# A change to a kernel

A Trainium2 kernel in raw Bass. Each change is traced through the code before it is run; then its result is given, and at the end why.

## The inputs

The reference program's inputs, by name, type and shape:

~~~text
L0_attn_a_hidden_states: float32 [2, 1024, 256]
L0_attn_a_Wq: float32 [256, 256]
L0_attn_a_bq: float32 [256]
L0_attn_a_Wk: float32 [256, 256]
L0_attn_a_bk: float32 [256]
L0_attn_a_Wv: float32 [256, 256]
L0_attn_a_bv: float32 [256]
L0_attn_a_Wo: float32 [256, 256]
L0_attn_a_bo: float32 [256]
L0_attn_b_wq: float32 [256, 256]
L0_attn_b_wk: float32 [256, 64]
L0_attn_b_wv: float32 [256, 64]
L0_attn_b_wo: float32 [256, 256]
L0_ffn_w_gate: float32 [256, 1024]
L0_ffn_w_up: float32 [256, 1024]
L0_ffn_w_down: float32 [1024, 256]
~~~

## The kernel

This version passes the check below. Parts that the changes do not touch are left out, as marked.

~~~python
from contextlib import ExitStack
import concourse.bass as bass
from concourse import mybir
F32 = mybir.dt.float32
BF16 = mybir.dt.bfloat16
ALU = mybir.AluOpType
ACT = mybir.ActivationFunctionType
AX = mybir.AxisListType
P = 128
BATCH, SEQ, D = 2, 1024, 256
TOKENS = BATCH * SEQ
TILES = TOKENS // P
BT = SEQ // P
DK = D // P
HEADS, HD = 32, 8
# ... lines 16 to 20 left out
INNER = 1024
BANK = 512
HALF = SEQ // BANK
GH = 4
GPB = HEADS // GH
GROUPS = BATCH * GPB
PARTS = 3
Q_PART = (0, 0, 1, 1, 0, 2)
K_PART = (0, 1, 0, 1, 2, 0)
ROWS = HD * len(Q_PART)
MROW = ROWS + 8
PAR = 64
UNITS = HALF * BT
# ... lines 34 to 39 stand in the diff
    return [(kind, kt + kind - qh * (BANK // P)) for kind in (0, 1)
            if kt + kind < BT and (kt + kind) // (BANK // P) == qh]
MASKED_UNITS = [u for u in range(UNITS) if masked_blocks(u)]
MPG = len(MASKED_UNITS)
def hybrid_kernel(nc, x_in, wq_a, bq_a, wk_a, bk_a, wv_a, bv_a, wo_a, bo_a,
                  wq_b, wk_b, wv_b, wo_b, w_gate, w_up, w_down, out):
    ctx = ExitStack()
    with ctx:
        def sb(name, shape, dt=F32):
            return ctx.enter_context(nc.sbuf_tensor(name, shape, dt))
        def sem(name):
            return ctx.enter_context(nc.semaphore(name))
# ... lines 52 to 58 left out
        ctx_rows = [dram(f"ctx_rows{a}", (GROUPS, GH, VW, SEQ), F32) for a in range(2)]
        inv_rows = [dram(f"inv_rows{a}", (BATCH, HEADS, SEQ), F32) for a in range(2)]
# ... lines 61 to 86 left out
        mres2 = sb("mres2", [P, HALF, CPH])
        nought = sb("nought", [P, HALF, CPH])
        mparts = sb("mparts", [P, HALF, 2, PARTS, CPH // 2], BF16)
# ... lines 90 to 131 stand in the diff
        x_loaded = [sem(f"x_loaded{b}") for b in range(BATCH)]
        w_loaded = [sem("wa_loaded"), sem("wb_loaded")]
        wf_loaded = sem("wf_loaded")
        bias_loaded = sem("bias_loaded")
        stacks_stored = sem("stacks_stored")
        max_loaded = [sem(f"max_stack_loaded{i}") for i in range(2)]
        st_loaded = [sem(f"stack_loaded{i}") for i in range(2)]
        mrow_stored = sem("mrow_stored")
        mrow_loaded = sem("mrow_loaded")
        ctx_stored = sem("ctx_stored")
        sums_loaded = sem("sums_loaded")
        inv_stored = sem("inv_stored")
        ctx_loaded = [sem(f"ctx_loaded{i}") for i in range(2)]
        out_stored = sem("out_stored")
        const_ready = sem("const_ready")
        area_set = sem("area_set")
        ln_stats, ln_mv, ln_sd, ln_rstd, ln_xn = (sem(s) for s in ("ln_stats", "ln_mv", "ln_sd", "ln_rstd", "ln_xn"))
        ln_tr, ln_evac = sem("ln_tr"), sem("ln_evac")
        proj_ready, hi_done, rest_done, mid_done, lo_done = (
            sem(s) for s in ("proj_ready", "hi_done", "rest_done", "mid_done", "lo_done"))
        v_ready, v_done = sem("v_ready"), sem("v_done")
        vaug_ready = sem("vaug_ready")
        max_ready, max_used = sem("max_ready"), sem("max_used")
        cols_ready, split_done, mparts_ready = sem("cols_ready"), sem("split_done"), sem("mparts_ready")
        mT_ready, mT_copied = sem("mT_ready"), sem("mT_copied")
        st_ready, exp_done, masked, pv_done, ctx_copied = (
# ... lines 158 to 164 stand in the diff
        QUARTERS = [
            [(0, 0, P), (0, 1, P), (1, 0, P), (1, 1, P)],
            [(0, 0, P), (0, 1, P), (1, 0, KV_HEADS * HD)],
        ]
        PCH = [2 * len(q) for q in QUARTERS]
        PBASE = [0, BATCH * PCH[0]]
        VCH = [BT // 2, 1]
        VBASE = [0, BATCH * VCH[0]]
        SD = 16 * len(Q_PART)
        NQ = [len(q) for q in QUARTERS]
        QBASE = [0, BATCH * NQ[0]]
        w_a = [[wqkvo[0], wqkvo[1], wqkvo[2], wqkvo[3]], [wqo_b[0], wkv_b[0], wkv_b[1], wqo_b[1]]]
        STACK_DMAS = 64
        def loads(G, buf):
            return STACK_DMAS // 2 * (G - buf) + STACK_DMAS
        block = ctx.enter_context(nc.Block())
        @block.sync
        def _(sp):
            for b in range(BATCH):
# ... lines 184 to 198 left out
            def store_stacks(a, b):
                for j, (w, m, rows) in enumerate(QUARTERS[a]):
                    n = QBASE[a] + b * NQ[a] + j
                    sp.wait_ge(lo_done, PBASE[a] + b * PCH[a] + 2 * j + 2)
                    for blk, part in enumerate((Q_PART, K_PART)[w]):
                        if a == 1 and w == 1:
                            dst = k_stacks_b[b * GPB:(b + 1) * GPB, blk * HD:(blk + 1) * HD, :]
                        else:
                            stacks = ((q_stacks, k_stacks), (q_stacks_b, None))[a][w]
                            g0 = b * GPB + m * (P // HD // GH)
                            dst = stacks[g0:g0 + P // HD // GH, :, blk * HD:(blk + 1) * HD, :]
                        sp.dma_start(dst, parts[0:rows, n % 2, part, :]).then_inc(stacks_stored, 16)
            def load_stack(a, g, buf, q, keys, done):
                for par in range(2):
                    lo = PAR * par
                    qs = (q_stacks, q_stacks_b)[a]
                    sp.dma_start(q[lo:lo + ROWS, buf, par::2, :],
# ... lines 216 to 225 left out
            def load_st_stack(a, g, buf):
                if not isinstance(g, int) or g >= 2 or a:
                    sp.wait_ge(st_ready, GH * UNITS * (GROUPS * a + g - 1))
                load_stack(a, g, buf, q_st, k_st, st_loaded[buf])
# ... lines 230 to 245 left out
            def group(a, g, buf, first=False, ahead=2):
                if ahead >= 2:
                    load_max_stack(a, g + 2, buf)
                if ahead >= 1:
                    load_st_stack(a, g + 1, 1 - buf)
                if not first:
                    store_ctx(a, g - 1, 1)
                move_max(a, g, buf, 1)
# ... lines 254 to 304 stand in the diff
            sp.wait_ge(out_stored, 16 * (TILES // 2))
        @block.tensor
        def _(pe):
            def norm_transpose(k, b):
                n = 2 * k + b
                for tp in range(BT // 2):
                    pe.wait_ge(ln_xn, BT * n + 2 * tp + 2)
                    if 4 * n + tp >= 2:
                        pe.wait_ge(ln_evac, 4 * n + tp - 1)
                    for t in range(2):
                        for d in range(DK):
                            mm = pe.transpose(psum[:, 6 + tp % 2, (t * DK + d) * P:(t * DK + d + 1) * P],
                                              xn[:, 2 * tp + t, d * P:(d + 1) * P], ident[:])
                    mm.then_inc(ln_tr, 1)
# ... lines 319 to 324 stand in the diff
                        if n >= 4:
                            pe.wait_ge(rest_done, n - 3)
                        for k in range(DK):
# ... lines 328 to 333 left out
                for v in range(VCH[a]):
                    n = VBASE[a] + b * VCH[a] + v
                    if n >= 2:
                        pe.wait_ge(v_done, n - 1)
                    for t in range(per):
                        tok = b * SEQ + (v * per + t) * P
                        for k in range(DK):
# ... lines 341 to 347 stand in the diff
                if c == 0:
# ... lines 349 to 356 left out
                else:
                    pieces, at = [], 0
                    while at < SEQ:
                        key = ((tile - 1) * P + at) % SEQ
# ... lines 361 to 370 stand in the diff
                if not isinstance(g, int) or n >= 1:
# ... lines 372 to 402 left out
            def group(a, g, buf, first=False, ahead=True):
                for u in range(UNITS):
                    if u == 3:
                        turn_max(a, g, 1)
                    if u == 11 and ahead:
                        turn_max(a, g + 1, 0)
                    scores(a, g, buf, u, 0)
# ... lines 410 to 437 stand in the diff
                    for w, base, done in ((wg, 0, gate_ready), (wu, 2, up_ready)):
                        if n >= 2:
                            pe.wait_ge(hid_done, n - 1)
                        for k in range(DK):
                            mm = pe.matmul(psum[:, base + r % 2, :], w[:, k, cols],
                                           xnT[:, k, c * BANK:(c + 1) * BANK], start=(k == 0), stop=(k == DK - 1))
                        mm.then_inc(done, 1)
            def down(f, c):
# ... lines 446 to 464 stand in the diff
                    max_scores(a, 0, 0, c)
# ... lines 466 to 468 left out
                with pe.Fori(0, (GROUPS - 2) // 2) as i:
                    group(a, 2 * i + 1, 1)
# ... lines 471 to 489 stand in the diff
                n = 2 * k + b
                act.wait_ge(ln_mv, n + 1)
                if n == 0:
                    act.wait_ge(const_ready, 1)
                act.activation(std[:], mv[:, :, 1], ACT.Sqrt, bias=eps[:]).then_inc(ln_sd, 1)
            def copy_transposed(k, b):
                n = 2 * k + b
                for tp in range(BT // 2):
                    act.wait_ge(ln_tr, 4 * n + tp + 1)
# ... lines 499 to 512 stand in the diff
                        dst = parts[0:rows, s % 2, 0, half * BANK:(half + 1) * BANK]
                        if a == 0:
                            act.activation(dst, psum[0:rows, n % 4, :], ACT.Identity,
                                           bias=bqk[:, w, m:m + 1]).then_inc(hi_done, 1)
# ... lines 517 to 526 stand in the diff
            def exps(a, g, u):
                G = GROUPS * a + g
                if not isinstance(g, int) or UNITS * G + u >= PRING:
                    act.wait_ge(pv_done, UNITS * G + u - PRING + 1)
# ... lines 531 to 540 left out
            def group(a, g, first=False):
                for u in range(UNITS):
                    exps(a, g, u)
                    if u == 0 and not first:
# ... lines 545 to 590 stand in the diff
                    ins = dve.bn_stats(stats[:, t, :], x[:, b * BT + t, :])
                ins.then_inc(ln_stats, 1)
# ... lines 593 to 604 left out
            def copy_v(a, b):
                for v in range(VCH[a]):
# ... lines 607 to 609 left out
                    if a == 0:
                        dve.tensor_tensor(
# ... lines 612 to 614 left out
                            ALU.add).then_inc(v_done, 1)
                    else:
# ... lines 617 to 632 stand in the diff
                            dve.wait_ge(lo_done, n - 1)
                        if a == 0:
                            dve.scalar_tensor_tensor(out=resid[0:rows, n % 2, :], in0=psum[0:rows, n % 4, :],
                                                     scalar=bqk[:, w, m:m + 1], in1=hi, op0=ALU.add,
                                                     op1=ALU.subtract).then_inc(rest_done, 1)
                        else:
# ... lines 639 to 653 stand in the diff
                G = GROUPS * a + g
                col = (head % 2) * (CPH // 2) + (head // 2) * (BT // HALF) + qt
# ... lines 656 to 678 left out
            def group(a, g, ahead=True):
                for u in range(UNITS):
                    if ahead:
                        maxima(a, g + 1, 2 * u)
                        maxima(a, g + 1, 2 * u + 1)
                    if u == 3:
# ... lines 685 to 764 stand in the diff
            pool.wait_ge(area_set, 1)
# ... lines 766 to 768 left out
# ... lines 769 to 785 stand in the diff
                else:
                    src = src.rearrange("p k (h d) -> p k h d", h=1).to_broadcast((P, BT, GH, HD))
                pool.tensor_copy(vaug[:, buf, :, :, 0:HD], src).then_inc(vaug_ready, 1)
# ... lines 789 to 821 left out
            def group(a, g, buf, ahead=True):
                for u in range(UNITS):
                    if a == 1 and u in MASKED_UNITS:
                        mask_probs(a, g, u)
                    if u == 1:
                        split_max(a, g, 1)
                    if u == 4 and ahead:
                        extend_v(a, g + 1, 1 - buf)
                    if u == 9 and ahead:
                        split_max(a, g + 1, 0)
# ... lines 832 to 836 left out
            pool.affine_select(out=band[:], in_=band[:], compare_op=ALU.is_gt, fill=0.0, base=WINDOW,
                               pattern=[[0, 2], [-1, 2 * P]], channel_multiplier=1).then_inc(area_set, 1)
            pool.wait_ge(area_set, 4)
            pool.memset(band[:, 0, 0:P], 0.0)
# ... lines 841 to 853 stand in the diff
                with pool.Fori(0, (GROUPS - 2) // 2) as i:
                    group(a, 2 * i + 1, 1)
# ... lines 856 to 872 left out
    for i, (shape, dtype) in enumerate(_OUTS):
# ... lines 874 to 878 left out
~~~

## The check

Each version is built for the chip and then run in the instruction-level simulator with its race detector on. The run must end, and the outputs must be finite and agree with the reference within bounds. A version can fail by a data race, a semaphore race, a deadlock, NaN or inf, wrong values, a read of memory that it has not written, or a refusal by the build. The simulator fills memory that was never written with NaN and refuses most reads of bytes that still belong to an earlier tile. The race detector takes semaphore waits and drains, with what follows from them, as order. Queue order serves between TensorE's matmuls and transposes, except in the row-tile case below; on another engine it does not order a compute instruction's write after an earlier compute instruction's read, whatever the distance. It also counts as data races, when nothing orders them, two engines on one PSUM bank and 32-partition quadrant, reads included; two matmuls from different row tiles of one tiling mode into one bank and quadrant; and two Pool instructions in which different Q7 cores both read or both write the same 16 partitions, the cores being counted from each operand's start partition. A wait on an engine's compute instruction covers its earlier compute instructions. Most reads of SBUF or PSUM bytes last written under another tensor's name are refused, padding included.

## Change 1, to the kernel above

~~~diff
--- before.py
+++ after.py
@@ -34,6 +34,8 @@
 CHUNKS = GH * BT
 CPH = CHUNKS // HALF
 PRING = 4
+AREA = 23552
+TWO_ONES = 1.0019378662109375
 VW = 32
 def masked_blocks(unit):
     qh, kt = divmod(unit, BT)
@@ -90,42 +92,44 @@
         mT = sb("mT", [CPH * PARTS, HALF, P], BF16)
         sums = sb("sums", [P, BATCH, 2 * P])
         isums = sb("isums", [P, BATCH, 2 * P])
-        area = sb("area", [P, 24576])
-        top = [0]
-        def carve(n_bytes, shape, dt):
-            size = 4 if dt == F32 else 2
+        area = sb("area", [P, AREA])
+        def carve(at, shape, dt):
             n = 1
-            for s in shape:
-                n *= s
-            a = top[0]
-            top[0] += n * size // 4
-            v = area[:, a:top[0]]
+            for size in shape:
+                n *= size
+            end = at + n * (4 if dt == F32 else 2) // 4
+            assert end <= AREA, end
+            v = area[:, at:end]
             if dt != F32:
                 v = v.bitcast(dt)
             names = "abcd"[:len(shape)]
             return v.rearrange("p (" + " ".join(names) + ") -> p " + " ".join(names),
-                               **{names[i]: shape[i] for i in range(len(shape))})
-        q_max, q_st = (carve(0, [2, GH, SEQ], BF16) for _ in range(2))
-        k_max, k_st = (carve(0, [2, GH // 2, SEQ], BF16) for _ in range(2))
-        vaug = carve(0, [2, BT, GH, VW], F32)
-        probs = carve(0, [PRING, GH, BANK], F32)
-        ctx_sb = carve(0, [HALF, BANK], F32)
-        parts = ctx_top = None
-        attention_top = top[0]
-        top[0] = attention_top - HALF * BANK - PRING * GH * BANK
-        parts = carve(0, [2, PARTS, SEQ], BF16)
-        resid = carve(0, [2, BANK], F32)
-        top[0] = attention_top - HALF * BANK - PRING * GH * BANK
-        ctxn = carve(0, [2, DK, BANK], F32)
-        inv = carve(0, [2, DK, BANK], F32)
-        top[0] = 0
-        hid = carve(0, [2, INNER // P, BANK], F32)
-        gated = carve(0, [2, BANK], F32)
-        mag = carve(0, [4, BANK], F32)
-        wins = carve(0, [6, BANK], BF16)
-        tally = carve(0, [4, BANK], BF16)
-        tally2 = carve(0, [4, BANK], BF16)
-        assert top[0] <= 24576 and attention_top <= 24576, (top[0], attention_top)
+                               **dict(zip(names, shape))), end
+        probs, at = carve(0, [PRING, GH, BANK], F32)
+        ctx_sb, at = carve(at, [HALF, BANK], F32)
+        ones_at = at
+        k_max, at = carve(at, [2, GH // 2, SEQ], BF16)
+        k_st, at = carve(at, [2, GH // 2, SEQ], BF16)
+        vaug_at = at
+        vaug, at = carve(at, [2, BT, GH, VW], F32)
+        q_st_at = at
+        q_st, at = carve(at, [2, GH, SEQ], BF16)
+        q_max_at = at
+        q_max, at = carve(at, [2, GH, SEQ], BF16)
+        q_max_end = at
+        hid, at = carve(0, [2, INNER // P, BANK], F32)
+        gated, at = carve(at, [2, BANK], F32)
+        mag, at = carve(at, [4, BANK], F32)
+        wins, at = carve(at, [6, BANK], BF16)
+        tally, at = carve(at, [4, BANK], BF16)
+        tally2, at = carve(at, [4, BANK], BF16)
+        assert at <= q_st_at
+        parts, at = carve(q_st_at, [2, PARTS, SEQ], BF16)
+        resid, at = carve(at, [2, BANK], F32)
+        assert at <= q_max_at
+        ctxn, at = carve(q_max_at, [2, DK, BANK], F32)
+        inv, at = carve(at, [2, DK, BANK], F32)
+        assert at <= q_max_end
         psum = ctx.enter_context(nc.psum_tensor("psum", [P, 8, BANK], F32))
         T_BANK = psum[:, 7, :].bitcast(BF16)
         PV_BANK = 6
@@ -158,7 +162,7 @@
             sem(s) for s in ("st_ready", "exp_done", "masked", "pv_done", "ctx_copied"))
         isums_ready, ctxn_ready, o_ready = sem("isums_ready"), sem("ctxn_ready"), sem("o_ready")
         turn_started, mask_started = sem("turn_started"), sem("mask_started")
-        x_biased, x_updated = sem("x_biased"), sem("x_updated")
+        x_biased, x_attended, x_fed = sem("x_biased"), sem("x_attended"), sem("x_fed")
         gate_ready, up_ready, silu_done, hid_done, mag_done, wins_done, tally_done, tally2_done, sparse_done, down_ready = (
             sem(s) for s in ("gate_ready", "up_ready", "silu_done", "hid_done", "mag_done", "wins_done",
                              "tally_done", "tally2_done", "sparse_done", "down_ready"))
@@ -254,51 +258,60 @@
                 store_ctx(a, g, 0)
                 if ahead >= 1:
                     move_max(a, g + 1, 1 - buf, 0)
+            def store_inverses(a, b):
+                sp.dma_start(sums[:, b, :],
+                             ctx_rows[a][b * GPB:(b + 1) * GPB, :, HD, :].rearrange(
+                                 "g i (s c) -> g i s c", c=2 * P)).then_inc(sums_loaded, 16)
+                sp.wait_ge(isums_ready, BATCH * a + b + 1)
+                sp.dma_start(inv_rows[a][b].rearrange("h (s c) -> h s c", c=2 * P),
+                             isums[:, b, :]).then_inc(inv_stored, 16)
+                sp.wait_ge(inv_stored, 16 * (BATCH * a + b + 1))
+            def load_ctx(a, b):
+                for c in (HALF * b, HALF * b + 1):
+                    qh = c % HALF
+                    if c >= 2:
+                        sp.wait_ge(o_ready, 8 * a + 2 * (c - 1))
+                    for m in range(DK):
+                        g0 = b * GPB + m * (GPB // DK)
+                        hs = HEADS // DK
+                        sp.dma_start(ctxn[:, c % 2, m, :],
+                                     ctx_rows[a][g0:g0 + GPB // DK, :, 0:HD, qh * BANK:(qh + 1) * BANK]
+                                     ).then_inc(ctx_loaded[c % 2], 16)
+                        sp.dma_start(inv[:, c % 2, m, :],
+                                     inv_rows[a][b, m * hs:(m + 1) * hs, qh * BANK:(qh + 1) * BANK].rearrange(
+                                         "h (o t) -> h o t", o=1).to_broadcast((hs, HD, BANK))
+                                     ).then_inc(ctx_loaded[c % 2], 16)
             for a in range(2):
                 store_stacks(a, 0)
                 sp.wait_ge(stacks_stored, SD * (QBASE[a] + NQ[a]))
-                sp.wait_ge(area_set, 5 + a)
+                sp.wait_ge(area_set, 5 + 2 * a)
                 load_max_stack(a, 0, 0)
-                load_st_stack(a, 0, 0)
                 load_max_stack(a, 1, 1)
                 store_stacks(a, 1)
                 sp.wait_ge(stacks_stored, SD * (QBASE[a] + BATCH * NQ[a]))
+                sp.wait_ge(area_set, 6 + 2 * a)
+                load_st_stack(a, 0, 0)
                 move_max(a, 0, 0, 0)
                 group(a, 0, 0, first=True)
-                with sp.Fori(0, (GROUPS - 4) // 2) as i:
+                with sp.Fori(0, GPB // 2) as i:
+                    group(a, 2 * i + 1, 1)
+                    group(a, 2 * i + 2, 0)
+                sp.wait_ge(ctx_stored, 16 * (HALF * (GROUPS * a + GPB) + 1))
+                store_inverses(a, 0)
+                with sp.Fori(GPB // 2, (GROUPS - 4) // 2) as i:
                     group(a, 2 * i + 1, 1)
                     group(a, 2 * i + 2, 0)
                 group(a, GROUPS - 3, 1)
                 group(a, GROUPS - 2, 0, ahead=1)
+                sp.wait_ge(max_ready, CHUNKS * GROUPS * (a + 1))
+                load_ctx(a, 0)
                 group(a, GROUPS - 1, 1, ahead=0)
                 store_ctx(a, GROUPS - 1, 1)
                 sp.wait_ge(ctx_stored, 16 * HALF * GROUPS * (a + 1))
-                for b in range(BATCH):
-                    sp.dma_start(sums[:, b, :],
-                                 ctx_rows[a][b * GPB:(b + 1) * GPB, :, HD, :].rearrange(
-                                     "g i (s c) -> g i s c", c=2 * P)).then_inc(sums_loaded, 16)
-                for b in range(BATCH):
-                    sp.wait_ge(isums_ready, BATCH * a + b + 1)
-                    sp.dma_start(inv_rows[a][b].rearrange("h (s c) -> h s c", c=2 * P),
-                                 isums[:, b, :]).then_inc(inv_stored, 16)
-                for c in range(BATCH * HALF):
-                    b, qh = divmod(c, HALF)
-                    if c == 0:
-                        sp.wait_ge(inv_stored, 16 * BATCH * (a + 1))
-                    if c >= 2:
-                        sp.wait_ge(o_ready, 8 * a + 2 * (c - 1))
-                    for m in range(DK):
-                        g0 = b * GPB + m * (GPB // DK)
-                        sp.dma_start(ctxn[:, c % 2, m, :],
-                                     ctx_rows[a][g0:g0 + GPB // DK, :, 0:HD, qh * BANK:(qh + 1) * BANK]
-                                     ).then_inc(ctx_loaded[c % 2], 16)
-                        hs = HEADS // DK
-                        sp.dma_start(inv[:, c % 2, m, :],
-                                     inv_rows[a][b, m * hs:(m + 1) * hs, qh * BANK:(qh + 1) * BANK].rearrange(
-                                         "h (o t) -> h o t", o=1).to_broadcast((hs, HD, BANK))
-                                     ).then_inc(ctx_loaded[c % 2], 16)
+                store_inverses(a, 1)
+                load_ctx(a, 1)
             for c in range(TILES // 2):
-                sp.wait_ge(x_updated, 8 * 3 + c + 1)
+                sp.wait_ge(x_fed, 8 + c + 1)
                 b, t = divmod(2 * c, BT)
                 sp.dma_start(out[b, t * P:(t + 2) * P, :].rearrange("(t p) d -> p t d", p=P),
                              x[:, 2 * c:2 * c + 2, :]).then_inc(out_stored, 16)
@@ -319,6 +332,8 @@
             def project(a, b):
                 pe.wait_ge(w_loaded[a], 64)
                 pe.wait_ge(ln_evac, 4 * (4 * a + b) + 4)
+                if a == 1:
+                    pe.wait_ge(hid_done, 8 * (3, 4)[b])
                 for j, (w, m, rows) in enumerate(QUARTERS[a]):
                     for half in range(HALF):
                         n = PBASE[a] + b * PCH[a] + 2 * j + half
@@ -341,7 +356,7 @@
                             mm = pe.matmul(psum[:, 4 + n % 2, t * width:(t + 1) * width], xnT[:, k, tok:tok + P],
                                            w_a[a][2][:, k, :], start=(k == 0), stop=(k == DK - 1))
                     mm.then_inc(v_ready, 1)
-            def max_scores(a, g, buf, c):
+            def max_scores(a, g, buf, c, split=False):
                 qh, r = divmod(c, CPH)
                 head, qt = divmod(r, BT // HALF)
                 tile, n = qh * (BT // HALF) + qt, CHUNKS * (GROUPS * a + g) + c
@@ -361,10 +376,17 @@
                         size = min(BANK - at % BANK, SEQ - key)
                         pieces.append((at, key, size))
                         at += size
-                for at, key, size in pieces:
-                    mm = pe.matmul(slot[:, at:at + size], q, keys[:, key:key + size], start=True, stop=True,
-                                   skip_group_check=True)
-                mm.then_inc(max_ready, 1)
+                def multiply(some):
+                    for at, key, size in some:
+                        mm = pe.matmul(slot[:, at:at + size], q, keys[:, key:key + size], start=True, stop=True,
+                                       skip_group_check=True)
+                    return mm
+                def rest():
+                    multiply([p for p in pieces if p[0] >= BANK]).then_inc(max_ready, 1)
+                multiply([p for p in pieces if p[0] < BANK])
+                if split:
+                    return rest
+                rest()
             def turn_max(a, g, qh):
                 n = HALF * (GROUPS * a + g) + qh
                 pe.wait_ge(mparts_ready, n + 1)
@@ -410,28 +432,32 @@
                     scores(a, g, buf, u, 1)
                     if ahead:
                         max_scores(a, g + 1, 1 - buf, 2 * u)
+                        second = max_scores(a, g + 1, 1 - buf, 2 * u + 1, split=True)
                     scores(a, g, buf, u, 2)
                     if ahead:
-                        max_scores(a, g + 1, 1 - buf, 2 * u + 1)
+                        second()
                     scores(a, g, buf, u, 3)
                     if u:
                         times_v(a, g, buf, u - 1)
                     elif not first:
                         times_v(a, g - 1, 1 - buf, UNITS - 1)
-            def project_out(a):
-                for c in range(BATCH * HALF):
+            def project_out(a, b):
+                for c in (HALF * b, HALF * b + 1):
                     pe.wait_ge(ctxn_ready, 4 * a + c + 1)
                     for pair in range(2):
-                        n = 8 * a + 2 * c + pair
-                        if n % 8 >= 2:
-                            pe.wait_ge(x_updated, 16 * a + n % 8 - 1)
+                        n = 2 * (c % HALF) + pair
+                        if n >= 2:
+                            pe.wait_ge(x_attended, 8 * a + 4 * b + n - 1)
                         for t in range(2):
                             tok = (2 * pair + t) * P
                             for m in range(DK):
-                                mm = pe.matmul(psum[:, pair, t * D:(t + 1) * D], ctxn[:, c % 2, m, tok:tok + P],
+                                mm = pe.matmul(psum[:, 6 + pair, t * D:(t + 1) * D], ctxn[:, c % 2, m, tok:tok + P],
                                                w_a[a][3][:, m, :], start=(m == 0), stop=(m == DK - 1))
                         mm.then_inc(o_ready, 1)
             def gate_up(f, c, h):
+                pe.wait_ge(ln_evac, 4 * (2 * (2 * f + 1) + c // HALF) + 4)
+                if f == 0 and c == 3 and h == 0:
+                    pe.wait_ge(rest_done, PBASE[1] + PCH[1])
                 for r in range(4):
                     n = 32 * f + 8 * c + 4 * h + r
                     cols = slice(h * 4 * P + r, (h + 1) * 4 * P, 4)
@@ -446,19 +472,16 @@
                 pe.wait_ge(sparse_done, 8 * f + 2 * c + 2)
                 for pair in range(2):
                     if c:
-                        pe.wait_ge(x_updated, 8 * (2 * f + 1) + 2 * (c - 1) + pair + 1)
+                        pe.wait_ge(x_fed, 8 * f + 2 * (c - 1) + pair + 1)
+                    if f == 0 and c == 2:
+                        pe.wait_ge(v_done, VBASE[1] + VCH[1])
                     for t in range(2):
                         tok = (2 * pair + t) * P
                         for i in range(INNER // P):
                             mm = pe.matmul(psum[:, 4 + pair, t * D:(t + 1) * D], hid[:, c % 2, i, tok:tok + P],
                                            wd[:, i, :], start=(i == 0), stop=(i == INNER // P - 1))
                     mm.then_inc(down_ready, 1)
-            pe.wait_ge(const_ready, 1)
-            for a in range(2):
-                for b in range(BATCH):
-                    norm_transpose(2 * a, b)
-                for b in range(BATCH):
-                    project(a, b)
+            def attend(a):
                 pe.wait_ge(rest_done, PBASE[a] + BATCH * PCH[a])
                 pe.wait_ge(v_done, VBASE[a] + BATCH * VCH[a])
                 for c in range(CHUNKS):
@@ -471,19 +494,37 @@
                     group(a, 2 * i + 2, 0)
                 group(a, GROUPS - 1, 1, ahead=False)
                 times_v(a, GROUPS - 1, 1, UNITS - 1)
-                project_out(a)
-                for b in range(BATCH):
-                    norm_transpose(2 * a + 1, b)
+            pe.wait_ge(const_ready, 1)
+            for b in range(BATCH):
+                norm_transpose(0, b)
+            for b in range(BATCH):
+                project(0, b)
+            for a in range(2):
+                attend(a)
+                project_out(a, 0)
+                norm_transpose(2 * a + 1, 0)
                 if a == 0:
                     pe.wait_ge(wf_loaded, 48)
-                for c in range(TOKENS // BANK):
-                    if c % HALF == 0:
-                        pe.wait_ge(ln_evac, 4 * (2 * (2 * a + 1) + c // HALF) + 4)
-                    gate_up(a, c, 0)
-                    if c:
-                        down(a, c - 1)
-                    gate_up(a, c, 1)
-                down(a, TOKENS // BANK - 1)
+                gate_up(a, 0, 0)
+                gate_up(a, 0, 1)
+                project_out(a, 1)
+                gate_up(a, 1, 0)
+                down(a, 0)
+                norm_transpose(2 * a + 1, 1)
+                gate_up(a, 1, 1)
+                gate_up(a, 2, 0)
+                down(a, 1)
+                gate_up(a, 2, 1)
+                if a == 0:
+                    norm_transpose(2, 0)
+                    project(1, 0)
+                gate_up(a, 3, 0)
+                down(a, 2)
+                gate_up(a, 3, 1)
+                down(a, 3)
+                if a == 0:
+                    norm_transpose(2, 1)
+                    project(1, 1)
         @block.scalar
         def _(act):
             def norm(k, b):
@@ -499,14 +540,12 @@
                     act.copy(xnT[:, :, (b * BT + 2 * tp) * P:(b * BT + 2 * tp + 2) * P].rearrange(
                         "p d (t c) -> p d t c", t=2),
                         psum[:, 6 + tp % 2, :].rearrange("p (t d c) -> p d t c", t=2, d=DK)).then_inc(ln_evac, 1)
-            def split(a):
-                total = BATCH * PCH[a]
-                for i in range(total + 1):
-                    if i < total:
-                        b, r = divmod(i, PCH[a])
-                        j, half = divmod(r, HALF)
+            def split(a, b):
+                for i in range(PCH[a] + 1):
+                    if i < PCH[a]:
+                        j, half = divmod(i, HALF)
                         w, m, rows = QUARTERS[a][j]
-                        n, s = PBASE[a] + i, QBASE[a] + b * NQ[a] + j
+                        n, s = PBASE[a] + b * PCH[a] + i, QBASE[a] + b * NQ[a] + j
                         if s >= 2 and half == 0:
                             act.wait_ge(stacks_stored, SD * (s - 1))
                         act.wait_ge(proj_ready, n + 1)
@@ -517,10 +556,9 @@
                         else:
                             act.copy(dst, psum[0:rows, n % 4, :]).then_inc(hi_done, 1)
                     if i:
-                        b, r = divmod(i - 1, PCH[a])
-                        j, half = divmod(r, HALF)
+                        j, half = divmod(i - 1, HALF)
                         w, m, rows = QUARTERS[a][j]
-                        n, s = PBASE[a] + i - 1, QBASE[a] + b * NQ[a] + j
+                        n, s = PBASE[a] + b * PCH[a] + i - 1, QBASE[a] + b * NQ[a] + j
                         act.wait_ge(rest_done, n + 1)
                         act.copy(parts[0:rows, s % 2, 1, half * BANK:(half + 1) * BANK],
                                  resid[0:rows, n % 2, :]).then_inc(mid_done, 1)
@@ -545,46 +583,65 @@
                         copy_ctx(a, g - 1, 1)
                     if u == BT:
                         copy_ctx(a, g, 0)
-            def feed_forward(f):
-                for c in range(TOKENS // BANK):
-                    for h in range(2):
-                        for r in range(5):
-                            n = 32 * f + 8 * c + 4 * h + r
-                            if r < 4:
-                                act.wait_ge(gate_ready, n + 1)
-                                if n >= 2:
-                                    act.wait_ge(hid_done, n - 1)
-                                act.activation(gated[:, r % 2, :], psum[:, r % 2, :], ACT.Silu).then_inc(silu_done, 1)
-                            if r:
-                                act.wait_ge(hid_done, n)
-                                if r == 1 and 8 * f + 2 * c + h:
-                                    act.wait_ge(wins_done, 3 * (8 * f + 2 * c + h))
-                                act.activation(mag[:, r - 1, :], hid[:, c % 2, 4 * h + r - 1, :],
-                                               ACT.Abs).then_inc(mag_done, 1)
-            act.wait_ge(bias_loaded, 64)
-            for a in range(2):
-                for b in range(BATCH):
-                    norm(2 * a, b)
-                    copy_transposed(2 * a, b)
-                split(a)
+            def silu_and_size(f, c, h):
+                for r in range(5):
+                    n = 32 * f + 8 * c + 4 * h + r
+                    if r < 4:
+                        act.wait_ge(gate_ready, n + 1)
+                        if n >= 2:
+                            act.wait_ge(hid_done, n - 1)
+                        act.activation(gated[:, r % 2, :], psum[:, r % 2, :], ACT.Silu).then_inc(silu_done, 1)
+                    if r:
+                        act.wait_ge(hid_done, n)
+                        if r == 1 and 8 * f + 2 * c + h:
+                            act.wait_ge(wins_done, 3 * (8 * f + 2 * c + h))
+                        act.activation(mag[:, r - 1, :], hid[:, c % 2, 4 * h + r - 1, :],
+                                       ACT.Abs).then_inc(mag_done, 1)
+            def attend(a):
                 group(a, 0, first=True)
                 with act.Fori(0, (GROUPS - 2) // 2) as i:
                     group(a, 2 * i + 1)
                     group(a, 2 * i + 2)
                 group(a, GROUPS - 1)
                 copy_ctx(a, GROUPS - 1, 1)
-                for b in range(BATCH):
-                    norm(2 * a + 1, b)
-                    copy_transposed(2 * a + 1, b)
-                feed_forward(a)
+            act.wait_ge(bias_loaded, 64)
+            for b in range(BATCH):
+                norm(0, b)
+                copy_transposed(0, b)
+            for b in range(BATCH):
+                split(0, b)
+            for a in range(2):
+                attend(a)
+                norm(2 * a + 1, 0)
+                copy_transposed(2 * a + 1, 0)
+                silu_and_size(a, 0, 0)
+                silu_and_size(a, 0, 1)
+                silu_and_size(a, 1, 0)
+                norm(2 * a + 1, 1)
+                copy_transposed(2 * a + 1, 1)
+                silu_and_size(a, 1, 1)
+                silu_and_size(a, 2, 0)
+                silu_and_size(a, 2, 1)
+                if a == 0:
+                    norm(2, 0)
+                    copy_transposed(2, 0)
+                    split(1, 0)
+                silu_and_size(a, 3, 0)
+                silu_and_size(a, 3, 1)
+                if a == 0:
+                    norm(2, 1)
+                    copy_transposed(2, 1)
+                    split(1, 1)
         @block.vector
         def _(dve):
             def norm(k, b):
                 n = 2 * k + b
                 if k == 0:
                     dve.wait_ge(x_loaded[b], 16)
+                elif k % 2:
+                    dve.wait_ge(x_attended, 8 * (k // 2) + 4 * (b + 1))
                 else:
-                    dve.wait_ge(x_updated, 8 * (k - 1) + 4 * (b + 1))
+                    dve.wait_ge(x_fed, 4 * (b + 1))
                 if n:
                     dve.wait_ge(ln_xn, BT * n)
                 for t in range(BT):
@@ -617,16 +674,12 @@
                         dve.tensor_copy(
                             vsb[:, b * GPB:(b + 1) * GPB, :, 0:HD].rearrange("p g k c -> p k g c"),
                             bank.rearrange("p (k g c) -> p k g c", k=BT, g=GPB)).then_inc(v_done, 1)
-            def split(a):
-                total = BATCH * PCH[a]
-                for i in range(total + 1):
-                    if i and i % PCH[a] == 0:
-                        copy_v(a, i // PCH[a] - 1)
-                    if i < total:
-                        b, r = divmod(i, PCH[a])
-                        j, half = divmod(r, HALF)
+            def split(a, b):
+                for i in range(PCH[a] + 1):
+                    if i < PCH[a]:
+                        j, half = divmod(i, HALF)
                         w, m, rows = QUARTERS[a][j]
-                        n, s = PBASE[a] + i, QBASE[a] + b * NQ[a] + j
+                        n, s = PBASE[a] + b * PCH[a] + i, QBASE[a] + b * NQ[a] + j
                         dve.wait_ge(hi_done, n + 1)
                         hi = parts[0:rows, s % 2, 0, half * BANK:(half + 1) * BANK]
                         if n >= 2:
@@ -639,15 +692,15 @@
                             dve.tensor_tensor(resid[0:rows, n % 2, :], psum[0:rows, n % 4, :], hi,
                                               ALU.subtract).then_inc(rest_done, 1)
                     if i:
-                        b, r = divmod(i - 1, PCH[a])
-                        j, half = divmod(r, HALF)
+                        j, half = divmod(i - 1, HALF)
                         w, m, rows = QUARTERS[a][j]
-                        n, s = PBASE[a] + i - 1, QBASE[a] + b * NQ[a] + j
+                        n, s = PBASE[a] + b * PCH[a] + i - 1, QBASE[a] + b * NQ[a] + j
                         dve.wait_ge(mid_done, n + 1)
                         dve.tensor_tensor(parts[0:rows, s % 2, 2, half * BANK:(half + 1) * BANK],
                                           resid[0:rows, n % 2, :],
                                           parts[0:rows, s % 2, 1, half * BANK:(half + 1) * BANK],
                                           ALU.subtract).then_inc(lo_done, 1)
+                copy_v(a, b)
             def maxima(a, g, c):
                 qh, r = divmod(c, CPH)
                 head, qt = divmod(r, BT // HALF)
@@ -685,80 +738,105 @@
                         copy_turned(a, g, 1)
                     if u == 11 and ahead:
                         copy_turned(a, g + 1, 0)
-            def project_out(a):
-                for b in range(BATCH):
-                    dve.wait_ge(sums_loaded, 16 * BATCH * (a + 1))
-                    dve.reciprocal(isums[:, b, :], sums[:, b, :]).then_inc(isums_ready, 1)
-                if a == 0:
-                    dve.wait_ge(x_biased, 1)
-                for c in range(BATCH * HALF):
-                    dve.wait_ge(ctx_loaded[c % 2], 64 * (2 * a + c // 2 + 1))
-                    dve.tensor_tensor(ctxn[:, c % 2], ctxn[:, c % 2], inv[:, c % 2], ALU.mult).then_inc(ctxn_ready, 1)
-                    for pair in range(2):
-                        n = 2 * c + pair
-                        dve.wait_ge(o_ready, 8 * a + n + 1)
-                        xs = x[:, 2 * n:2 * n + 2, :].rearrange("p t d -> p (t d)")
-                        dve.tensor_tensor(xs, psum[:, pair, :], xs, ALU.add).then_inc(x_updated, 1)
-            def feed_forward(f):
-                for c in range(TOKENS // BANK):
-                    for h in range(2):
-                        n0 = 8 * f + 2 * c + h
-                        if c >= 2 and h == 0:
-                            dve.wait_ge(down_ready, 8 * f + 2 * (c - 1))
-                        for r in range(4):
-                            n = 4 * n0 + r
-                            dve.wait_ge(up_ready, n + 1)
-                            dve.wait_ge(silu_done, n + 1)
-                            dve.tensor_tensor(hid[:, c % 2, 4 * h + r, :], psum[:, 2 + r % 2, :], gated[:, r % 2, :],
-                                              ALU.mult).then_inc(hid_done, 1)
-                        if h == 0 and c:
-                            add_down(f, c - 1)
-                        dve.wait_ge(mag_done, 4 * (n0 + 1))
-                        if n0:
-                            dve.wait_ge(tally2_done, 4 * n0)
-                        for lo, w0, w1 in ((0, 0, 3), (1, 3, 5), (2, 5, 6)):
-                            k = w1 - w0
-                            dve.tensor_tensor(wins[:, w0:w1, :], mag[:, lo:lo + 1, :].to_broadcast((P, k, BANK)),
-                                              mag[:, lo + 1:4, :], ALU.is_ge).then_inc(wins_done, 1)
-                        dve.wait_ge(wins_done, 3 * (n0 + 1))
-                        if n0:
-                            dve.wait_ge(sparse_done, n0)
-                        for r, (i, j, op) in enumerate(((0, 1, ALU.add), (3, 4, ALU.add), (5, 1, ALU.subtract),
-                                                        (2, 4, ALU.add))):
-                            dve.tensor_tensor(tally[:, r, :], wins[:, i, :], wins[:, j, :], op).then_inc(tally_done, 1)
-                        for r, (i, op) in enumerate(((2, ALU.add), (0, ALU.subtract), (3, ALU.subtract), (5, ALU.add))):
-                            dve.wait_ge(tally_done, 4 * n0 + r + 1)
-                            dve.tensor_tensor(tally2[:, r, :], tally[:, r, :], wins[:, i, :], op).then_inc(tally2_done, 1)
-                        for r, (need, op) in enumerate(((2.0, ALU.is_ge), (1.0, ALU.is_ge), (0.0, ALU.is_ge),
-                                                        (1.0, ALU.is_le))):
-                            dve.wait_ge(tally2_done, 4 * n0 + r + 1)
-                            ins = dve.scalar_tensor_tensor(out=hid[:, c % 2, 4 * h + r, :], in0=tally2[:, r, :], scalar=need,
-                                                           in1=hid[:, c % 2, 4 * h + r, :], op0=op, op1=ALU.mult)
-                        ins.then_inc(sparse_done, 1)
-                add_down(f, TOKENS // BANK - 1)
+            def invert_sums(a, b):
+                dve.wait_ge(sums_loaded, 16 * (BATCH * a + b + 1))
+                dve.reciprocal(isums[:, b, :], sums[:, b, :]).then_inc(isums_ready, 1)
+            def divide_ctx(a, c):
+                dve.wait_ge(ctx_loaded[c % 2], 64 * (2 * a + c // 2 + 1))
+                dve.tensor_tensor(ctxn[:, c % 2], ctxn[:, c % 2], inv[:, c % 2], ALU.mult).then_inc(ctxn_ready, 1)
+            def add_attention(a, c):
+                for pair in range(2):
+                    n = 2 * c + pair
+                    dve.wait_ge(o_ready, 8 * a + n + 1)
+                    xs = x[:, 2 * n:2 * n + 2, :].rearrange("p t d -> p (t d)")
+                    dve.tensor_tensor(xs, psum[:, 6 + pair, :], xs, ALU.add).then_inc(x_attended, 1)
+            def hidden(f, c, h):
+                n0 = 8 * f + 2 * c + h
+                if c >= 2 and h == 0:
+                    dve.wait_ge(down_ready, 8 * f + 2 * (c - 1))
+                for r in range(4):
+                    n = 4 * n0 + r
+                    dve.wait_ge(up_ready, n + 1)
+                    dve.wait_ge(silu_done, n + 1)
+                    dve.tensor_tensor(hid[:, c % 2, 4 * h + r, :], psum[:, 2 + r % 2, :], gated[:, r % 2, :],
+                                      ALU.mult).then_inc(hid_done, 1)
+                if h == 0 and c:
+                    add_down(f, c - 1)
+                dve.wait_ge(mag_done, 4 * (n0 + 1))
+                if n0:
+                    dve.wait_ge(tally2_done, 4 * n0)
+                for lo, w0, w1 in ((0, 0, 3), (1, 3, 5), (2, 5, 6)):
+                    k = w1 - w0
+                    dve.tensor_tensor(wins[:, w0:w1, :], mag[:, lo:lo + 1, :].to_broadcast((P, k, BANK)),
+                                      mag[:, lo + 1:4, :], ALU.is_ge).then_inc(wins_done, 1)
+                dve.wait_ge(wins_done, 3 * (n0 + 1))
+                if n0:
+                    dve.wait_ge(sparse_done, n0)
+                for r, (i, j, op) in enumerate(((0, 1, ALU.add), (3, 4, ALU.add), (5, 1, ALU.subtract),
+                                                (2, 4, ALU.add))):
+                    dve.tensor_tensor(tally[:, r, :], wins[:, i, :], wins[:, j, :], op).then_inc(tally_done, 1)
+                for r, (i, op) in enumerate(((2, ALU.add), (0, ALU.subtract), (3, ALU.subtract), (5, ALU.add))):
+                    dve.wait_ge(tally_done, 4 * n0 + r + 1)
+                    dve.tensor_tensor(tally2[:, r, :], tally[:, r, :], wins[:, i, :], op).then_inc(tally2_done, 1)
+                for r, (need, op) in enumerate(((2.0, ALU.is_ge), (1.0, ALU.is_ge), (0.0, ALU.is_ge),
+                                                (1.0, ALU.is_le))):
+                    dve.wait_ge(tally2_done, 4 * n0 + r + 1)
+                    ins = dve.scalar_tensor_tensor(out=hid[:, c % 2, 4 * h + r, :], in0=tally2[:, r, :], scalar=need,
+                                                   in1=hid[:, c % 2, 4 * h + r, :], op0=op, op1=ALU.mult)
+                ins.then_inc(sparse_done, 1)
             def add_down(f, c):
                 for pair in range(2):
                     dve.wait_ge(down_ready, 8 * f + 2 * c + pair + 1)
                     xs = x[:, 4 * c + 2 * pair:4 * c + 2 * pair + 2, :].rearrange("p t d -> p (t d)")
-                    dve.tensor_tensor(xs, psum[:, 4 + pair, :], xs, ALU.add).then_inc(x_updated, 1)
-            dve.wait_ge(bias_loaded, 64)
-            for a in range(2):
-                for b in range(BATCH):
-                    norm(2 * a, b)
-                split(a)
+                    dve.tensor_tensor(xs, psum[:, 4 + pair, :], xs, ALU.add).then_inc(x_fed, 1)
+            def attend(a):
                 for c in range(CHUNKS):
                     maxima(a, 0, c)
                     if c == CPH + 7:
                         copy_turned(a, 0, 0)
                 group(a, 0)
-                with dve.Fori(0, (GROUPS - 2) // 2) as i:
+                with dve.Fori(0, GPB // 2) as i:
+                    group(a, 2 * i + 1)
+                    group(a, 2 * i + 2)
+                invert_sums(a, 0)
+                with dve.Fori(GPB // 2, (GROUPS - 2) // 2) as i:
                     group(a, 2 * i + 1)
                     group(a, 2 * i + 2)
                 group(a, GROUPS - 1, ahead=False)
-                project_out(a)
-                for b in range(BATCH):
-                    norm(2 * a + 1, b)
-                feed_forward(a)
+                divide_ctx(a, 0)
+                divide_ctx(a, 1)
+            dve.wait_ge(bias_loaded, 64)
+            for b in range(BATCH):
+                norm(0, b)
+            for b in range(BATCH):
+                split(0, b)
+            for a in range(2):
+                attend(a)
+                if a == 0:
+                    dve.wait_ge(x_biased, 1)
+                add_attention(a, 0)
+                add_attention(a, 1)
+                norm(2 * a + 1, 0)
+                invert_sums(a, 1)
+                hidden(a, 0, 0)
+                hidden(a, 0, 1)
+                for c in (2, 3):
+                    divide_ctx(a, c)
+                    add_attention(a, c)
+                hidden(a, 1, 0)
+                norm(2 * a + 1, 1)
+                hidden(a, 1, 1)
+                hidden(a, 2, 0)
+                hidden(a, 2, 1)
+                if a == 0:
+                    norm(2, 0)
+                    split(1, 0)
+                hidden(a, 3, 0)
+                hidden(a, 3, 1)
+                add_down(a, 3)
+                if a == 0:
+                    norm(2, 1)
+                    split(1, 1)
         @block.gpsimd
         def _(pool):
             pool.memset(ident[:], 0.0).then_inc(area_set, 1)
@@ -769,17 +847,20 @@
             pool.tensor_copy(ident_bf[:], ident[:])
             pool.memset(nought[:], 0.0)
             pool.memset(eps[:], EPS).then_inc(const_ready, 1)
-            def set_area():
-                for t, value in ((q_max, 0.0), (q_st, 0.0), (k_max, 1.0), (k_st, 1.0)):
-                    pool.memset(t, value)
-                pool.memset(vaug[:].rearrange("p a b c d -> p (a b c d)"), 1.0).then_inc(area_set, 1)
+            def set_area(first):
+                if first:
+                    pool.memset(area[:, q_max_at:q_max_end], 0.0)
+                    pool.memset(area[:, ones_at:vaug_at], TWO_ONES)
+                    pool.memset(area[:, vaug_at:q_st_at], 1.0).then_inc(area_set, 1)
+                else:
+                    pool.memset(area[:, q_st_at:q_max_at], 0.0).then_inc(area_set, 1)
             def extend_v(a, g, buf):
                 G = GROUPS * a + g
                 if not isinstance(g, int) or g >= 2:
                     pool.wait_ge(pv_done, UNITS * (G - 1))
                 if isinstance(g, int) and g == 0:
                     pool.wait_ge(v_done, VBASE[a] + BATCH * VCH[a])
-                pool.wait_ge(area_set, 5 + a)
+                pool.wait_ge(area_set, 5 + 2 * a)
                 src = vsb[:, g, :, 0:(GH * HD, HD)[a]]
                 if a == 0:
                     src = src.rearrange("p k (h d) -> p k h d", d=HD)
@@ -841,13 +922,15 @@
             for a in range(2):
                 if a == 1:
                     pool.wait_ge(down_ready, 8)
-                set_area()
+                set_area(first=True)
                 if a == 0:
                     pool.wait_ge(bias_loaded, 64)
                     pool.wait_ge(ln_xn, BATCH * BT)
                     pool.tensor_tensor(x[:], x[:], bo_rows[:].rearrange("p (o d) -> p o d", o=1).to_broadcast(
                         (P, TILES, D)), ALU.add).then_inc(x_biased, 1)
-                pool.wait_ge(area_set, 5 + a)
+                pool.wait_ge(stacks_stored, SD * (QBASE[a] + BATCH * NQ[a]))
+                set_area(first=False)
+                pool.wait_ge(area_set, 5 + 2 * a)
                 extend_v(a, 0, 0)
                 split_max(a, 0, 0)
                 group(a, 0, 0)
~~~

### Trace

1. The diff, hunk by hunk.
 - Constants: AREA = 23552 words, and TWO_ONES.
 - Carving: new offsets. `parts`/`resid` now lie over `q_st`, `ctxn`/`inv` over `q_max`, and `hid`, `gated`, `mag`, `wins`, `tally`, `tally2` over `probs`, `ctx_sb`, `k_max`, `k_st`, `vaug`.
 - Semaphores: `x_updated` becomes `x_attended` and `x_fed`.
 - SP: `store_inverses` and `load_ctx` per batch; `load_ctx(a, 0)` moves before the last group; `area_set` targets become 5, 6, 7, 8.
 - PE: `max_scores` can be issued in two parts; `project_out` moves from banks 0 and 1 to banks 6 and 7 and goes per batch; feed-forward and the next projection interleave.
 - ACT and DVE: the same interleaving, with `split(a, b)`, `silu_and_size`, `hidden`, `divide_ctx`, `add_attention`.
 - Pool: `set_area(first)` runs in two parts.

2. Space, in words. `probs` 0–8192, `ctx_sb` –9216, `k_max` –11264, `k_st` –13312, `vaug` –15360, `q_st` –19456, `q_max` –23552. That equals AREA. `hid` 0–8192, `gated` –9216, `mag` –11264, `wins` –12800, `tally` –13824, `tally2` –14848, under 15360. `parts` 15360–18432, `resid` –19456. `ctxn` 19456–21504, `inv` –23552. Every assert holds, and the area is smaller than before.

3. Is TWO_ONES two bf16 ones? 1 + 0x3F80/2^23 = 1 + 16256/8388608 = 1.0019378662109375, so the word is 0x3F803F80 and each half is 1.0. The value is right.

4. `set_area`. The band fill is waited for at 4, so the first call gives 5, the second 6, then 7 and 8, matching `5 + 2 * a` and `6 + 2 * a`. Can the first call at a=1 overwrite live feed-forward buffers? `pool.wait_ge(down_ready, 8)` follows `down(0, 3)`, which waits `sparse_done` 8, so `mag`, `wins` and the tallies are finished. `ctxn` was last read by `project_out(0, 1)`, earlier on PE. The second part waits `stacks_stored, SD * (QBASE[a] + BATCH * NQ[a])`: 96*8 = 768, then 96*14 = 1344. Every store out of `parts` has landed by then, and `lo_done` lies before those stores, so `resid` is free too.

5. Does the stack order deadlock? In `split(1, 1)`, s=13 waits 96*12, which needs s=11 stored by `store_stacks(1, 1)`. SP reaches that after `area_set` 7, which needs `down(0, 3)`; PE issues that before `norm_transpose(2, 1)` and `project(1, 1)`. There is no cycle. At a=0, s=6 needs only `area_set` 5, which comes before Pool's wait for the stacks.

6. First inverses. After SP's first loop, groups up to 8 have run: `store_ctx(a, 7, 1)` and `store_ctx(a, 8, 0)` make 2*8 + 1 = 17 stores, as `HALF * (GROUPS * a + GPB) + 1` asks. DVE stops in `invert_sums(a, 0)` after its group 8, whose maxima for group 9 are already made, so SP can finish its group 8. That completes.

7. Bank 6 in `project_out`. `PV_BANK = 6` holds the attention result, which ACT copies out. PE ends `attend` with `times_v(a, GROUPS - 1, 1, UNITS - 1)` and goes straight to `project_out(a, 0)`. Its c=0 waits `ctxn_ready, 4 * a + c + 1`, which is 1 for a=0; pair 0 has n=0, so there is no `x_attended` wait. Then it matmuls into `psum[:, 6 + pair, ...]`, bank 6, all 128 partitions.
 What does `ctxn_ready` 1 imply? DVE's `divide_ctx(a, 0)` waits `ctx_loaded[0]` at 64, from SP's `load_ctx(a, 0)`. SP issues that after `group(a, GROUPS - 2, 0, ahead=1)` and a `max_ready` wait, before `group(a, GROUPS - 1, 1, ahead=0)`. DVE's own last group has no `maxima` and turns the last columns at u=3. Nothing printed in this chain includes ACT's `copy_ctx(a, GROUPS - 1, 1)`.

8. Could that copy be ordered otherwise? The ACT sequence is `group(a, GROUPS - 1)`, then `copy_ctx(a, GROUPS - 1, 1)`, which must follow the last `times_v`. PE waits for nothing from ACT between that `times_v` and bank 6. The body of `times_v` is left out, but a wait placed ahead of its matmuls could cover only the earlier half, because the last copy needs the last `pv_done`. Formerly `load_ctx` came after `ctx_stored, 16 * HALF * GROUPS * (a + 1)` and the output went to banks 0 and 1; both protections are gone. The Trainium skill's PSUM page says that TensorE and ScalarE on one bank and quadrant at once raise a collision. Here the write may also land before the copy reads.

9. Bank 7: `turn_max(a, 15, 1)` is emptied by DVE's `copy_turned` before `divide_ctx` on the same engine, so `ctxn_ready` covers it.

10. `gated` over `ctx_sb`. `gated[:, 1]` is words 8704–9216, the same as `ctx_sb` half 1, which the DMA of `store_ctx(a, 15, 1)` reads. For f=0, n=1, ACT waits `gate_ready` 2 and no `hid_done`, then writes `gated[:, 1]`. PE reaches `gate_up` through `norm_transpose(1, 0)`, fed by DVE's `norm(1, 0)`, which stands before `invert_sums(a, 1)`. So no wait ties this write to `ctx_stored` 32*16. This is a second unordered pair. `hid` itself is safe: DVE writes it after `invert_sums(a, 1)`, whose `sums_loaded` follows every context store.

11. Remaining places. `project(1, 0)` on banks 0–3 waits `hid_done` 24 after `gate_up(0, 2, 1)`, closing reads by DVE and, through `silu_done`, by ACT. `gate_up(0, 3, 0)` waits `rest_done, PBASE[1] + PCH[1]`. `down(0, 2)` waits `v_done` for bank 4. TensorE feed-forward order matches DVE's: `down(0, 0)` needs `sparse_done` 2, given before `hidden(0, 1, 0)`.

12. Weighing. Layout, counters and progress hold. Two orders are missing: ACT's last context copy against PE's first output projection in bank 6, and ACT's gate against the last context DMAs. The first is met earliest, at the end of attention 0. Finite wrong values could follow from the overwrite, but the race detector should report the unordered pair first. The forecast is a data race on PSUM bank 6.

Verdict before the run: it fails with a data race (chance of passing: 5 in 100).

### Result

The version failed with a semaphore race.

~~~text
SemaphoreRace: Activation (I-6003) waits for semaphore $106 stacks_stored >= 288, which can be met by SP (I-84) (incremented it to 208), SP (I-85) (incremented it to 224), SP (I-86) (incremented it to 240), SP (I-87) (incremented it to 256), SP (I-88) (incremented it to 272), SP (I-89) (incremented it to 288) and also by SP (I-91) (incremented it to 304), SP (I-92) (incremented it to 320), SP (I-93) (incremented it to 336), SP (I-94) (incremented it to 352), SP (I-95) (incremented it to 368), SP (I-96) (incremented it to 384): on hardware the wait may pass after either.
~~~

## Trying a fix

ACT's wait for 288 at s=4 needs quarters 0 to 2. I-84 to I-89 are quarter 2's stores (208 to 288), I-91 to I-96 quarter 3's (304 to 384). The old split(a) waited before copying quarter 3's last middle part, hence before its stores. The new split(0, 0) finishes that part first, so quarter 3's DMAs are ordered after neither the wait nor quarter 2's increments. At s=11 the wait for 960 has the same slip with quarter 10's stores, up to 1056. A batch's first quarter must wait for all SD * s; later quarters keep s - 1, since their order holds. Steps 8 and 10 also name real missing orders: one PE wait for the last context store, ahead of bank 6, supplies both.

~~~diff
--- before.py
+++ after.py
@@ -444,4 +444,5 @@
             def project_out(a, b):
                 for c in (HALF * b, HALF * b + 1):
+                    pe.wait_ge(ctx_stored, 16 * HALF * GROUPS * (a + 1))
                     pe.wait_ge(ctxn_ready, 4 * a + c + 1)
                     for pair in range(2):
@@ -548,5 +549,5 @@
                         n, s = PBASE[a] + b * PCH[a] + i, QBASE[a] + b * NQ[a] + j
                         if s >= 2 and half == 0:
-                            act.wait_ge(stacks_stored, SD * (s - 1))
+                            act.wait_ge(stacks_stored, SD * (s - (j > 0)))
                         act.wait_ge(proj_ready, n + 1)
                         dst = parts[0:rows, s % 2, 0, half * BANK:(half + 1) * BANK]
~~~

The batch-start waits become 384, 768 and 1056, every store issued so far, and the next stores need ACT's later copies. SP reaches those stores without them, so no cycle arises. The context wait is 512, then 1024; SP stores the last group without needing project_out, and gate_up follows it, which closes bank 6 and gated. The left-out bodies could hide another unordered pair in the interleaving, which is the main risk. Chance of passing: 72 in 100.

The patched version passed the check.

The run confirms the patch as a whole; the patched version was not run on a chip. Neither the bank 6 and `gated` pairs nor s=11 failed in a run, so the PE line is not proven. "must wait for all SD * s" is false: a counter per slot of `parts` would serve, and at s=8 the old count of 672 was already safe, because the attention before it follows SP's wait for 768. The patch cures the race with more order than needed: at s=4 ACT also waits for the other slot's stores, and PE for the context DMAs where bank 6 needs only the copies; `gated` does need those DMAs, but only before ACT's first write to it. Both give up overlap.

## Why change 1 failed

The rule that decides the case is that, on a semaphore shared by several DMAs, an increment outside a wait's count that the waiting engine does not already know to have landed is safe only when it is ordered after the wait or after the counted increments. The Trainium skill's DMA page gives the reason: engines finish independently, and a later DMA's completions can fill the count. Formerly ACT's own order held the later stores behind the wait. A chip would be harmed, since ACT could overwrite slot 0 of `parts` while stores still read it.

The trace in hindsight. Step 5 fell short, though its finding of no deadlock holds. It took up the `stacks_stored` waits only with "does the stack order deadlock?", at s=13 and s=6. It did not ask whether other stores could meet a count, and never tried the first quarter of the second batch, s=4. The removed `for i in range(total + 1)` beside the new `for i in range(PCH[a] + 1)` gave the sign that a copy had moved ahead of that wait.

Step 12 was false in saying that the counters hold and in calling the bank 6 fault the one met earliest: the failing wait stands before attention begins.

Steps 7, 8 and 10 found two further missing orders. The patched version closes both with `pe.wait_ge(ctx_stored, 16 * HALF * GROUPS * (a + 1))`, provided that the body of `store_ctx`, which is left out, waits for ACT's copy before it issues the DMA. That either would have failed on its own is likely, but not run; nor was s=11 alone. The space and `TWO_ONES` figures recheck.

To carry over. When a software-pipelined loop is cut into separate calls, recheck at each cut every wait on a semaphore shared by several DMAs: list which DMAs can now be in flight there, and whether a later one's increments could meet the count.
